# A change to a kernel

A Trainium2 kernel in raw Bass. Each change is traced through the code before it is run; then its result is given, and at the end why.

## The inputs

The reference program's inputs, by name, type and shape:

~~~text
x: float32 [2, 256, 256]
fside_BxSxS_0: float32 [2, 256, 256]
ctx_1024: float32 [2, 4096, 256]
L0_xattn_Wq: float32 [256, 256]
L0_xattn_bq: float32 [256]
L0_xattn_Wk: float32 [256, 256]
L0_xattn_bk: float32 [256]
L0_xattn_Wv: float32 [256, 256]
L0_xattn_bv: float32 [256]
L0_xattn_Wp: float32 [256, 256]
L0_xattn_bp: float32 [256]
L0_attn_q_w: float32 [256, 256]
L0_attn_q_b: float32 [256]
L0_attn_k_w: float32 [256, 256]
L0_attn_k_b: float32 [256]
L0_attn_v_w: float32 [256, 256]
L0_attn_v_b: float32 [256]
L0_attn_o_w: float32 [256, 256]
L0_attn_o_b: float32 [256]
L0_ffn_w1s: float32 [256, 1024]
L0_ffn_w2s: float32 [256, 1024]
L0_ffn_w3s: float32 [1024, 256]
L0_ffn_W1: float32 [8, 256, 1024]
L0_ffn_W2: float32 [8, 256, 1024]
L0_ffn_W3: float32 [8, 1024, 256]
L0_ffn_Wg: float32 [256, 8]
L1_xattn_w_q: float32 [256, 256]
L1_xattn_b_q: float32 [256]
L1_xattn_w_k: float32 [256, 256]
L1_xattn_b_k: float32 [256]
L1_xattn_w_v: float32 [256, 256]
L1_xattn_b_v: float32 [256]
L1_xattn_w_o: float32 [256, 256]
L1_xattn_b_o: float32 [256]
L1_attn_Wqkv: float32 [768, 256]
L1_attn_bqkv: float32 [768]
L1_attn_Wout: float32 [256, 256]
L1_attn_bout: float32 [256]
L1_attn_Wimp: float32 [1, 256]
L1_attn_bimp: float32 [1]
L1_attn_Walpha: float32 [16, 256]
L1_attn_balpha: float32 [16]
L1_attn_spike_threshold: float32 []
L1_attn_log_k: float32 [16]
L1_attn_qk_scale: float32 []
L1_ffn_W_r: float32 [256, 256]
L1_ffn_W_k: float32 [256, 256]
L1_ffn_W_v: float32 [256, 256]
L1_ffn_mu_r: float32 [256]
L1_ffn_mu_k: float32 [256]
L2_xattn_Wq: float32 [256, 256]
L2_xattn_bq: float32 [256]
L2_xattn_Aq: float32 [16, 256]
L2_xattn_Bq: float32 [256, 16]
L2_xattn_Wf: float32 [512, 256]
L2_xattn_bf: float32 [512]
L2_xattn_Af: float32 [16, 256]
L2_xattn_Bf: float32 [512, 16]
L2_xattn_Wp: float32 [256, 256]
L2_xattn_bp: float32 [256]
L2_xattn_Ap: float32 [16, 256]
L2_xattn_Bp: float32 [256, 16]
L2_attn_W_in: float32 [256, 1024]
L2_attn_conv_w: float32 [512, 1, 4]
L2_attn_conv_b: float32 [512]
L2_attn_W_x: float32 [512, 33]
L2_attn_W_dt: float32 [512, 1]
L2_attn_b_dt: float32 [512]
L2_attn_A_log: float32 [16]
L2_attn_D: float32 [512]
L2_attn_W_out: float32 [512, 256]
L2_ffn_Wg: float32 [256, 8]
L2_ffn_W1: float32 [8, 256, 1024]
L2_ffn_b1: float32 [8, 1024]
L2_ffn_W2: float32 [8, 1024, 256]
L2_ffn_b2: float32 [8, 256]
L3_xattn_q_w: float32 [256, 256]
L3_xattn_k_w: float32 [256, 256]
L3_xattn_norm_w: float32 [256]
L3_xattn_gate_w: float32 [256, 256]
L3_xattn_gate_b: float32 [256]
L3_attn_Wq: float32 [256, 512]
L3_attn_Wk: float32 [256, 512]
L3_attn_Wv: float32 [256, 512]
L3_attn_Wo: float32 [512, 256]
L3_ffn_Wq: float32 [256, 256]
L3_ffn_Wk_c: float32 [256, 64]
L3_ffn_Wv_c: float32 [256, 64]
L3_ffn_Wk: float32 [64, 256]
L3_ffn_Wv: float32 [64, 256]
L3_ffn_Wo: float32 [256, 256]
L3_ffn_W_shared_in: float32 [256, 1024]
L3_ffn_W_shared_out: float32 [512, 256]
L3_ffn_W1_shared: float32 [256, 1024]
L3_ffn_W2_experts: float32 [8, 512, 256]
L3_ffn_Wg_gate: float32 [256, 2]
L3_ffn_We_gate: float32 [256, 8]
L3_ffn_group_bias: float32 [2]
L3_ffn_expert_bias: float32 [8]
L3_ffn_norm1_w: float32 [256]
L3_ffn_norm2_w: float32 [256]
~~~

## The kernel

This version passes the check below. Parts that the changes do not touch are left out, as marked.

~~~python
from contextlib import ExitStack, contextmanager
import concourse.bass as bass
import numpy as np
from concourse import mybir
F32 = mybir.dt.float32
ACT = mybir.ActivationFunctionType
ALU = mybir.AluOpType
AX = mybir.AxisListType
P = 128
B = 2
T = 256
C = 256
# ... lines 13 to 15 left out
NTOK = B * T
TB = T // P
S = 4096
# ... lines 19 to 28 left out
def stage(nc, *names):
    es = ExitStack()
    k = nc.next_id()
    sems = [es.enter_context(nc.semaphore(f"{n}_{k}")) for n in names]
    with nc.Block() as block:
        yield (block, *sems)
    nums = [s.num for s in sems]
    run = [nums[0]]
    for n in nums[1:] + [None]:
        if n is None or n != run[-1] + 1:
            nc.gpsimd.sem_clear(range(run[0], run[-1] + 1))
            run = []
        run.append(n)
    release(nc)
    BEFORE[id(nc)] = es
# ... lines 44 to 58 left out
    def sb(self, name, shape, dt=F32):
        return self.es.enter_context(self.nc.sbuf_tensor(f"{self.prefix}_{name}", shape, dt))
# ... lines 61 to 66 left out
def load(nc, pairs, vector=None, pool_engine=None):
    vector, pool_engine = vector or [], pool_engine or []
    with stage(nc, "loaded_sp", "loaded_act", "dve_done", "pool_done") as (block, loaded_sp, loaded_act, dve_done, pool_done):
# ... lines 70 to 86 left out
        def _(gp):
            for n, one in enumerate(pool_engine):
                one().then_inc(pool_done, 1)
                gp.wait_ge(pool_done, n + 1)
def normalize(nc, K, X, xn, xnT, eps, rms=False, w=None):
    with pool(nc, f"nrm{nc.next_id()}") as p:
# ... lines 93 to 100 left out
        with stage(nc, "dve_step", "var_ready", "sd_ready", "rows_ready", "turned", "stored") as \
                (block, dve_step, var_ready, sd_ready, rows_ready, turned, stored):
            @block.vector
            def _(dve):
                step = Steps(dve, dve_step)
                for t in range(NT):
                    nc.vector.bn_stats(stats[:, t, :], X[:, t, :]).then_inc(dve_step, 1)
                step.n = NT
                dve.wait_ge(dve_step, step.n)
                for t in range(NT):
                    nc.vector.bn_aggr(mv[:, t, :], stats[:, t, :]).then_inc(dve_step, 1)
                step.n += NT
                dve.wait_ge(dve_step, step.n)
# ... lines 114 to 144 left out
def gemms(nc, K, jobs, ring=4):
    with pool(nc, f"gem{nc.next_id()}") as p:
        banks = p.ps("banks", [P, ring, 512])
        turn = [sum(1 for j in jobs[:n] if j[4] == jobs[n][4]) for n in range(len(jobs))]
        with stage(nc, "product_ready", "dve_took", "act_took", "dve_step", "act_step") as \
                (block, product_ready, dve_took, act_took, dve_step, act_step):
# ... lines 151 to 169 left out
            def _(dve):
                step = Steps(dve, dve_step)
# ... lines 172 to 208 left out
def store_parts(nc, K, jobs, SLOTS=6, pool_engine=()):
    with pool(nc, f"prt{nc.next_id()}") as p:
# ... lines 211 to 214 left out
        with stage(nc, "product_ready", "first_ready", "rest_ready", "second_ready", "third_ready", "pool_done",
# ... lines 216 to 267 left out
            def _(gp):
                for n, one in enumerate(pool_engine):
                    one().then_inc(pool_done, 1)
                    gp.wait_ge(pool_done, n + 1)
# ... lines 272 to 313 left out
def long_attention(nc, K, items, outs, scale, key_loads, next_loads, lead=2):
    N, n = len(items), items[0].units
# ... lines 316 to 328 left out
    with pool(nc, f"sta{nc.next_id()}") as p:
# ... lines 330 to 340 left out
        with stage(nc, "pool_step", "unit_ready", "max_taken", "max_ready", "max_split", "max_turned", "shifted", "probs_ready",
# ... lines 342 to 487 left out
            def _(gp):
                step = Steps(gp, pool_step)
                def divide(g):
                    gp.wait_ge(inverted, g + 1)
                    nc.gpsimd.tensor_tensor(outs[g], num[:, g % NR, :], den[:, g % NR, :], ALU.mult).then_inc(out_ready, 1)
                for h in range(N):
                    gp.wait_ge(max_ready, h + 1)
                    if h >= MR:
                        gp.wait_ge(max_turned, h - MR + 1)
                    split_maxima(nc, step, neg[:, h % 2, :], rest[:], split[:, h % MR, :, :]).then_inc(max_split, 1)
                    gp.wait_ge(max_split, h + 1)
# ... lines 499 to 502 left out
                gp.wait_ge(out_ready, N // GROUP)
def short_attention(nc, K, q, k, values, outs, scale, mask, HP=2 * D, next_loads=()):
    CHUNKS = HP // (2 * D)
    PAIRS = H // 2
    N = B * PAIRS
# ... lines 508 to 526 left out
    with pool(nc, f"sht{nc.next_id()}") as p:
# ... lines 528 to 536 left out
        with stage(nc, "pool_step", "unit_ready", "max_taken", "max_split", "max_turned", "shifted", "probs_ready",
# ... lines 538 to 653 left out
            def _(gp):
                step = Steps(gp, pool_step)
                def divide(g):
                    gp.wait_ge(inverted, g + 1)
                    nc.gpsimd.tensor_tensor(outs(g), num[:, g % NR, :], den[:, g % NR, :], ALU.mult).then_inc(out_ready, 1)
                for u in range(N):
                    gp.wait_ge(max_taken, u + 1)
                    if u >= MR:
                        gp.wait_ge(max_turned, u - MR + 1)
                    split_maxima(nc, step, neg[:, u % 2, :], rest[:], split[:, u % MR, :, :]).then_inc(max_split, 1)
                    gp.wait_ge(max_split, u + 1)
# ... lines 665 to 668 left out
                gp.wait_ge(out_ready, N // GROUP)
# ... lines 670 to 734 left out
def part_jobs(W, n_out, xT, bias, stacks, which, kc=KC, extra=None):
# ... lines 736 to 740 left out
def cross_attention(nc, K, X, arrays, specs, name):
# ... lines 742 to 745 left out
    with pool(nc, name) as p:
# ... lines 747 to 765 left out
        with turns(nc, B) as b:
# ... lines 767 to 805 left out
            with stage(nc, "kept") as (block, kept):
# ... lines 807 to 859 left out
def channel_mix(nc, K, X, arrays, specs):
    with pool(nc, "l1f") as p:
# ... lines 862 to 873 left out
        with stage(nc, "dve_step") as (block, dve_step):
            @block.vector
            def _(dve):
                step = Steps(dve, dve_step)
# ... lines 878 to 900 left out
def routed_geglu(nc, K, X, arrays, specs):
    with pool(nc, "l0f") as p:
# ... lines 903 to 923 left out
        with stage(nc, "dve_step") as (block, dve_step):
            @block.vector
            def _(dve):
                step = Steps(dve, dve_step)
# ... lines 928 to 934 left out
        def experts(e, n):
            with pool(nc, f"exp{nc.next_id()}") as p2:
                psA = p2.ps("psA", [P, 2, 512])
                psG = p2.ps("psG", [P, 2, 512])
                psY = p2.ps("psY", [P, NT, 512])
                with stage(nc, "chosen_ready", "loaded1", "loaded0", "inner_ready", "gelu_ready", "hidden_ready",
# ... lines 941 to 1005 left out
def hyperbolic_attention(nc, K, X, arrays, specs):
    NQ = 2 * H
    with pool(nc, "l1a") as p:
# ... lines 1009 to 1015 left out
        with pool(nc, "l1b") as p1:
# ... lines 1017 to 1043 left out
            with stage(nc, "dve_step", "squares_ready", "norms_ready", "space_ready", "time_ready", "act_step", "soft_ready",
                       "log_ready", "safe_ready", "rows_cleared") as \
                    (block, dve_step, squares_ready, norms_ready, space_ready, time_ready, act_step, soft_ready, log_ready,
                     safe_ready, rows_cleared):
                @block.gpsimd
                def _(gp):
# ... lines 1050 to 1064 left out
                def _(dve):
                    step = Steps(dve, dve_step)
# ... lines 1067 to 1116 left out
def hyperbolic_softmax(nc, K, b, turned, coef, spikes, v, y):
    with pool(nc, f"hyp{b}") as p:
# ... lines 1119 to 1128 left out
        with stage(nc, "unit_ready", "bank_read", "root_in", "root_ready", "sum_ready", "log_ready", "square_ready", "top_ready",
                   "exp_ready", "act_read", "y_ready", "y_copied", "dve_step", "scaled") as \
                (block, unit_ready, bank_read, root_in, root_ready, sum_ready, log_ready, square_ready, top_ready,
                 exp_ready, act_read, y_ready, y_copied, dve_step, scaled):
# ... lines 1133 to 1178 left out
            def _(dve):
                step = Steps(dve, dve_step)
# ... lines 1181 to 1214 left out
            def _(gp):
                for h in range(H):
                    gp.wait_ge(root_ready, h + 1)
                    nc.gpsimd.tensor_tensor(Dm[:, h, :], Dm[:, h, :], R[:, h, :], ALU.add).then_inc(sum_ready, 1)
                for h in range(H):
                    gp.wait_ge(log_ready, h + 1)
# ... lines 1221 to 1264 left out
def pooled_softmax(nc, K, X, xn, q2, alpha, zn, znT, cx, next_loads, NKT):
# ... lines 1266 to 1281 left out
    with pool(nc, "l3z") as p:
# ... lines 1283 to 1291 left out
        with stage(nc, "next_loaded", "unit_ready", "dve_took", "act_took", "top_step", "top_ready", "exp_ready", "h_ready",
# ... lines 1293 to 1377 left out
                        src = dst if u < SU else sc[:, i % 2, S:S + T]
                        if u < SU:
                            dve.wait_ge(act_took, taken(n, False))
                        tops_done(nc.vector.tensor_reduce(tops[:, i % 2, u:u + 1], src, AX.X, ALU.max))
                        if u == SU:
                            if i >= 2:
                                dve.wait_ge(exp_ready, i - 1)
                            tops_done(nc.vector.tensor_reduce(top[:, i % 2:i % 2 + 1], tops[:, i % 2, :], AX.X, ALU.max, negate=True))
                            nc.vector.tensor_scalar(top[:, i % 2:i % 2 + 1], top[:, i % 2:i % 2 + 1], 1.0 / 16.0, None, ALU.mult).then_inc(top_ready, 1)
                    if kind == "probs" and u == PU - 1:
                        dve.wait_ge(h_ready, i + 1)
                        dve.wait_ge(exp_ready, i + 1)
                        one, h = tot[:, i % 2:i % 2 + 1], ht[:, i % 2, :]
                        blend(nc.vector.reciprocal(one, one))
                        blend(nc.vector.scalar_tensor_tensor(out=h, in0=psH[:, i % 2, 0:C], scalar=one, in1=xn[:, i, :], op0=ALU.mult, op1=ALU.subtract))
                        blend(nc.vector.tensor_tensor(h, h, alpha[:, i, :], ALU.mult))
                        blend(nc.vector.tensor_tensor(h, h, xn[:, i, :], ALU.add))
                        nc.vector.tensor_tensor(X[:, i, :], X[:, i, :], h, ALU.add).then_inc(blended, 1)
                dve.wait_ge(blended, NT)
def state_space(nc, K, X, arrays, specs):
    DI = 2 * C
    CH = DI // P
    NS = 16
    with pool(nc, "l2s") as p:
        w = Weights(nc, p, "L2_attn", arrays, specs)
        xn = p.sb("xn", [P, NT, C])
        xnT = p.sb("xnT", [P, KC, NTOK])
        xi = p.sb("xi", [P, CH, NTOK])
        z = p.sb("z", [P, CH, NTOK])
        conv = p.sb("conv", [P, CH, NTOK])
        xs = p.sb("xs", [P, CH, NTOK])
        xp = p.sb("xp", [2 * NS + 1, NTOK])
        raw = p.sb("raw", [P, CH, NTOK])
        delta = p.sb("delta", [P, CH, NTOK])
        dx = p.sb("dx", [P, CH, NTOK])
        A = p.sb("A", [P, NS])
        yT = p.sb("yT", [P, CH, NTOK])
        normalize(nc, K, X, xn, xnT, 1e-5)
        gemms(nc, K, project_T(w["in"], DI, xnT, lambda m: vcopy(nc, xi[:, m, :]), "v")
              + project_T(w["in"][:, :, DI:], DI, xnT, lambda m: (lambda ps, step: nc.scalar.activation(z[:, m, :], ps, ACT.Silu)), "s"))
        with stage(nc, "dve_step", "conv_ready", "act_step", "act_done") as (block, dve_step, conv_ready, act_step, act_done):
            @block.vector
            def _(dve):
                step = Steps(dve, dve_step)
                for m in range(CH):
                    step(nc.vector.tensor_scalar(conv[:, m, :], xi[:, m, :], w["conv_w"][:, m, 3:4], w["conv_b"][:, m:m + 1], ALU.mult, ALU.add))
                    out, src = (x[:, m, :].rearrange("p (b t) -> p b t", b=B) for x in (conv, xi))
                    for s in range(1, 4):
                        step(nc.vector.scalar_tensor_tensor(out=out[:, :, s:T], in0=src[:, :, 0:T - s], scalar=w["conv_w"][:, m, 3 - s:4 - s],
                                                            in1=out[:, :, s:T], op0=ALU.mult, op1=ALU.add))
                dve.sem_inc(conv_ready, 1)
            @block.scalar
            def _(act):
                act.wait_ge(conv_ready, 1)
                nc.scalar.activation(xs[:], conv[:], ACT.Silu).then_inc(act_done, 1)
                nc.scalar.activation(A[:], w["A_log"], ACT.Exp).then_inc(act_done, 1)
                act.wait_ge(act_done, 2)
                nc.scalar.mul(A[:], A[:], -1.0).then_inc(act_done, 1)
                act.wait_ge(act_done, 3)
        gemms(nc, K, [(2 * NS + 1, NTOK, [(w["x"][:, m, :], xs[:, m, :]) for m in range(CH)], vcopy(nc, xp[:]), "v")])
        gemms(nc, K, [(P, NTOK, [(w["dt"][:, m * P:(m + 1) * P], xp[0:1, :])], vbias(nc, raw[:, m, :], w["b_dt"][:, m:m + 1]), "v") for m in range(CH)])
        with stage(nc, "act_step", "soft_ready", "dve_step") as (block, act_step, soft_ready, dve_step):
            @block.scalar
            def _(act):
                step = Steps(act, act_step)
                step(nc.scalar.activation(delta[:], raw[:], ACT.Abs))
                step(nc.scalar.activation(delta[:], delta[:], ACT.Exp, scale=-1.0))
                nc.scalar.activation(delta[:], delta[:], ACT.Ln, bias=K["ones"][:, 0:1]).then_inc(soft_ready, 1)
            @block.vector
            def _(dve):
                step = Steps(dve, dve_step)
                dve.wait_ge(act_step, 1)
                step(nc.vector.tensor_scalar(raw[:], raw[:], 0.0, None, ALU.max))
                dve.wait_ge(soft_ready, 1)
                step(nc.vector.tensor_tensor(delta[:], delta[:], raw[:], ALU.add))
                step(nc.vector.tensor_tensor(dx[:], delta[:], xs[:], ALU.mult))
        with pool(nc, "l2t") as p2:
            psB = p2.ps("psB", [P, 2, 512])
            psC = p2.ps("psC", [P, 2, 512])
            psY = p2.ps("psY", [P, CH, 512])
            decay = p2.sb("decay", [P, 3, NTOK])
            Bs = p2.sb("Bs", [P, 2, NTOK])
# ... lines 1460 to 1467 stand in the diff
                        if s >= 2:
                            pe.wait_ge(read_ready, (s - 1) * CH)
                            pe.wait_ge(b_copied, s - 1)
                        n = 2 * NS + 1
                        for ps, r in ((psB, 1 + s), (psC, 1 + NS + s)):
                            last = nc.tensor.matmul(ps[:, s % 2, :], K["ident"][0:n, r:r + 1].to_broadcast([n, P]), xp[:, :], start=True, stop=True)
                        last.then_inc(spread, 1)
                    spread_rows(0)
                    for s in range(NS):
                        if s + 1 < NS:
                            spread_rows(s + 1)
                        for m in range(CH):
                            i = s * CH + m
                            pe.wait_ge(read_ready, i + 1)
                            nc.tensor.matmul(psY[:, m, :], K["ident"], hc[:, i % 3, :], start=s == 0, stop=s == NS - 1).then_inc(summed, 1)
                @block.scalar
                def _(act):
# ... lines 1485 to 1491 stand in the diff
                        if i % CH == 1 and i // CH + 1 < NS:
                            copy_b(i // CH + 1)
                        if i >= 3:
                            act.wait_ge(states_ready, 2 * (i - 2))
                        nc.scalar.activation(decay[:, i % 3, :], delta[:, i % CH, :], ACT.Exp, scale=A[:, i // CH:i // CH + 1]).then_inc(decay_ready, 1)
# ... lines 1497 to 1506 stand in the diff
                            c = slice(b * T, (b + 1) * T)
                            nc.vector.tensor_tensor_scan(h[:, i % 2, c], decay[:, i % 3, c], u[:, i % 3, c], 0.0, ALU.mult, ALU.add).then_inc(states_ready, 1)
                        dve.wait_ge(states_ready, 2 * (i + 1))
                        if i >= 3:
                            dve.wait_ge(summed, i - 2)
                        nc.vector.tensor_tensor(hc[:, i % 3, :], psC[:, s % 2, :], h[:, i % 2, :], ALU.mult).then_inc(read_ready, 1)
                    dve.wait_ge(summed, N)
                    step = Steps(dve, dve_step)
                    for m in range(CH):
                        step(nc.vector.scalar_tensor_tensor(out=yT[:, m, :], in0=xs[:, m, :], scalar=w["D"][:, m:m + 1], in1=psY[:, m, :],
                                                            op0=ALU.mult, op1=ALU.add))
# ... lines 1518 to 1529 stand in the diff
        xn = p.sb("xn", [P, NT, C])
        xnT = p.sb("xnT", [P, KC, NTOK])
        W1 = [p.sb(f"W1_{i}", [P, KC, FF]) for i in range(2)]
        W2 = [p.sb(f"W2_{i}", [P, FC, C]) for i in range(2)]
        score = p.sb("score", [P, E, NT])
        rank = p.sb("rank", [P, E * NT])
        over = p.sb("over", [P, E, NT])
        same = p.sb("same", [P, E, NT])
        scores = p.sb("scores", [P, E, NTOK])
        junk = p.sb("junk", [P, 2, NTOK])
        def sources(e):
            one = bass.ds(e, 1)
            return [arrays["M1"][one].rearrange("o (k p) n -> p (o k) n", p=P), arrays["M2"][one].rearrange("o (k p) n -> p (o k) n", p=P)]
        w = Weights(nc, p, "L2_ffn", arrays, specs, zip((W1[0][:], W2[0][:]), sources(0)))
        normalize(nc, K, X, xn, xnT, 1e-5)
        gemms(nc, K, project_rows(w["gate"], E, xnT, lambda t: (lambda ps, step: nc.scalar.activation(score[:, :, t], ps, ACT.Sigmoid)), "s"))
        gemms(nc, K, [(P, NTOK, [("turn", score[:, e, t:t + 1].to_broadcast([P, P]), t * P) for t in range(NT)], scopy(nc, scores[:, e, :]), "s")
                      for e in range(E)])
        with stage(nc, "dve_step", "counted") as (block, dve_step, counted):
            @block.vector
            def _(dve):
                step = Steps(dve, dve_step)
                for n in range(E * NT):
                    e, t = n // NT, n % NT
                    if n:
                        dve.wait_ge(counted, 2 * n)
                    nc.vector.tensor_scalar(junk[:, 0, :], scores[:, e, :], score[:, e, t:t + 1], 0.0, ALU.is_gt, ALU.add,
                                            accum_out=over[:, e, t:t + 1]).then_inc(counted, 1)
                    nc.vector.scalar_tensor_tensor(out=junk[:, 1, :], in0=scores[:, e, :], scalar=score[:, e, t:t + 1], in1=w["before"][:, t, :],
                                                   op0=ALU.is_equal, op1=ALU.mult, accum_out=same[:, e, t:t + 1]).then_inc(counted, 1)
                dve.wait_ge(counted, 2 * E * NT)
                step(nc.vector.tensor_tensor(rank[:], over[:].rearrange("p e t -> p (e t)"), same[:].rearrange("p e t -> p (e t)"), ALU.add))
        rk = p.sb("rk", [P, 2 * NT])
        sc = p.sb("sc", [P, 2 * NT])
        b1 = p.sb("b1", [P, 2 * FC])
        b2 = p.sb("b2", [1, 2 * C])
        place = p.sb("place", [P, NT, P])
        placeT = p.sb("placeT", [P, NT, P])
        exT = p.sb("exT", [P, KC, P])
        hT = p.sb("hT", [P, FC, P])
        rows = p.sb("rows", [P, C])
        flat_score = score[:].rearrange("p e t -> p (e t)")
        with turns(nc, E // 2) as pair:
            e = pair * 2
            with pool(nc, "l2e") as p2:
                psX = p2.ps("psX", [P, KC, P])
                psP = p2.ps("psP", [P, NT, P])
                psH = p2.ps("psH", [P, 2, 4, P])
                psR = p2.ps("psR", [P, C])
                psY = p2.ps("psY", [P, 2, 512])
                with stage(nc, "picked", "placed", "gathered", "turned", "gathered_copied", "turned_copied", "inner_ready",
                           "gelu_ready", "rows_ready", "rows_copied", "y_ready", "y_taken", "loaded1", "loaded0") as \
                        (block, picked, placed, gathered, turned, gathered_copied, turned_copied, inner_ready,
                         gelu_ready, rows_ready, rows_copied, y_ready, y_taken, loaded1, loaded0):
                    @block.sync
                    def _(sp):
                        for dst, src in zip((W1[1][:], W2[1][:]), sources(e + 1)):
                            sp.dma_start(dst, src).then_inc(loaded1, 16)
                        sp.wait_ge(rows_ready, 1)
                        for dst, src in zip((W1[0][:], W2[0][:]), sources(e + 2)):
                            sp.dma_start(dst, src).then_inc(loaded0, 16)
                        sp.wait_ge(loaded1, 32)
                        sp.wait_ge(loaded0, 32)
                    @block.tensor
                    def _(pe):
                        for i in range(2):
                            pe.wait_ge(placed, NT * (i + 1))
                            for k in range(KC):
                                for t in range(NT):
                                    last = nc.tensor.matmul(psX[:, k, :], xn[:, t, k * P:(k + 1) * P], place[:, t, :], start=t == 0, stop=t == NT - 1)
                            last.then_inc(gathered, 1)
                            for t in range(NT):
                                last = nc.tensor.transpose(psP[:, t, :], place[:, t, :], K["ident"])
                            last.then_inc(turned, 1)
                            pe.wait_ge(gathered_copied, i + 1)
                            if i:
                                pe.wait_ge(loaded1, 32)
                            for f in range(FC):
                                if i:
                                    pe.wait_ge(gelu_ready, f // 4 * 4 + 4)
# ... lines 1610 to 1665 left out
def rope_and_groups(nc, K, X, arrays, specs):
    HID = 512
    HC = HID // P
    with pool(nc, "l3f") as p:
# ... lines 1670 to 1724 left out
        with stage(nc, "added") as (block, added):
# ... lines 1726 to 1729 left out
def group_weights(nc, p, logit, gate):
    G, EG = 2, E // 2
    names = ("gmax", "gsum", "gp", "emax", "esum", "ep", "prob", "rank", "cmp")
    shapes = ((P, NT), (P, NT), (P, NT, G), (P, NT, G), (P, NT, G), (P, NT, E), (P, NT, E), (P, NT, E), (P, NT, E))
    gmax, gsum, gp, emax, esum, ep, prob, rank, cmp = (p.sb(n, list(s)) for n, s in zip(names, shapes))
    with stage(nc, "dve_step", "shifted", "exp_ready") as (block, dve_step, shifted, exp_ready):
        @block.scalar
        def _(act):
            act.wait_ge(shifted, 2)
            nc.scalar.activation(gp[:], gp[:], ACT.Exp).then_inc(exp_ready, 1)
            nc.scalar.activation(ep[:], ep[:], ACT.Exp).then_inc(exp_ready, 1)
        @block.vector
        def _(dve):
            V = nc.vector
            step = Steps(dve, dve_step)
# ... lines 1745 to 1751 left out
            V.tensor_tensor(gp[:], logit[:, :, 0:G], each(gmax[:], G), ALU.subtract).then_inc(shifted, 1)
# ... lines 1753 to 1756 left out
            step(V.tensor_reduce(gsum[:], gp[:], AX.X, ALU.add))
            step(V.reciprocal(gsum[:], gsum[:]))
            step(V.tensor_tensor(gp[:], gp[:], each(gsum[:], G), ALU.mult))
# ... lines 1760 to 1762 left out
            step(V.tensor_tensor(emax[:, :, 1], gp[:, :, 1], gp[:, :, 0], ALU.is_gt))
            step(V.tensor_scalar(emax[:, :, 0], emax[:, :, 1], -1.0, 1.0, ALU.mult, ALU.add))
            step(V.tensor_tensor(gp[:], gp[:], emax[:], ALU.mult))
            step(V.tensor_tensor(by_group(prob), by_group(prob), each(flat(gp), EG), ALU.mult))
# ... lines 1767 to 1792 left out
def build(nc, x, out, arrays, specs, layers=None):
    with pool(nc, "top") as p:
# ... lines 1795 to 1815 left out
        with stage(nc, "stored") as (block, stored):
# ... lines 1817 to 1969 left out
def lay_out(inputs, layers=None):
    arrays, specs = {}, {}
    for name, blocks in layouts(inputs).items():
# ... lines 1973 to 1975 left out
    arrays.update(big_arrays(inputs))
# ... lines 1977 to 1986 left out
def kernel(**inputs):
# ... lines 1988 to 1992 left out
    arrays, specs = lay_out({k: _np.asarray(v) for k, v in inputs.items()})
# ... lines 1994 to 1998 left out
~~~

## The check

Each version is built for the chip and then run in the instruction-level simulator with its race detector on. The run must end, and the outputs must be finite and agree with the reference within bounds. A version can fail by a data race, a semaphore race, a deadlock, NaN or inf, wrong values, a read of memory that it has not written, or a refusal by the build. The simulator fills memory that was never written with NaN and refuses most reads of bytes that still belong to an earlier tile.

## Change 1, to the kernel above

~~~diff
--- before.py
+++ after.py
@@ -1460,8 +1460,8 @@
             u = p2.sb("u", [P, 3, NTOK])
             h = p2.sb("h", [P, 2, NTOK])
             hc = p2.sb("hc", [P, 3, NTOK])
-            with stage(nc, "spread", "b_copied", "input_ready", "decay_ready", "states_ready", "read_ready", "summed", "dve_step") as \
-                    (block, spread, b_copied, input_ready, decay_ready, states_ready, read_ready, summed, dve_step):
+            with stage(nc, "spread", "b_copied", "input_ready", "pool_input_ready", "decay_ready", "states_ready", "read_ready", "summed", "dve_step") as \
+                    (block, spread, b_copied, input_ready, pool_input_ready, decay_ready, states_ready, read_ready, summed, dve_step):
                 @block.tensor
                 def _(pe):
                     def spread_rows(s):
@@ -1485,7 +1485,8 @@
                     def copy_b(s):
                         act.wait_ge(spread, s + 1)
                         if s >= 2:
-                            act.wait_ge(input_ready, (s - 1) * CH)
+                            act.wait_ge(pool_input_ready, s - 1)
+                            act.wait_ge(input_ready, (s - 1) * (CH - 1))
                         nc.scalar.copy(Bs[:, s % 2, :], psB[:, s % 2, :]).then_inc(b_copied, 1)
                     copy_b(0)
                     for i in range(NS * CH):
@@ -1497,10 +1498,20 @@
                 @block.vector
                 def _(dve):
                     N = NS * CH
+                    def inputs(i):
+                        s, m = i // CH, i % CH
+                        dve.wait_ge(b_copied, s + 1)
+                        nc.vector.tensor_tensor(u[:, i % 3, :], Bs[:, s % 2, :], dx[:, m, :], ALU.mult).then_inc(input_ready, 1)
+                    inputs(0)
                     for i in range(N):
                         s, m = i // CH, i % CH
+                        if (i + 1) % CH != CH - 1 and i + 1 < N:
+                            inputs(i + 1)
                         dve.wait_ge(decay_ready, i + 1)
-                        dve.wait_ge(input_ready, i + 1)
+                        if m == CH - 1:
+                            dve.wait_ge(pool_input_ready, s + 1)
+                        else:
+                            dve.wait_ge(input_ready, s * (CH - 1) + m + 1)
                         if i >= 2:
                             dve.wait_ge(read_ready, i - 1)
                         for b in range(B):
@@ -1518,12 +1529,12 @@
                         step(nc.vector.tensor_tensor(yT[:, m, :], yT[:, m, :], z[:, m, :], ALU.mult))
                 @block.gpsimd
                 def _(gp):
-                    for i in range(NS * CH):
-                        s, m = i // CH, i % CH
+                    for s in range(NS):
+                        i = s * CH + CH - 1
                         gp.wait_ge(b_copied, s + 1)
-                        if i >= 3:
+                        if s:
                             gp.wait_ge(states_ready, 2 * (i - 2))
-                        nc.gpsimd.tensor_tensor(u[:, i % 3, :], Bs[:, s % 2, :], dx[:, m, :], ALU.mult).then_inc(input_ready, 1)
+                        nc.gpsimd.tensor_tensor(u[:, i % 3, :], Bs[:, s % 2, :], dx[:, CH - 1, :], ALU.mult).then_inc(pool_input_ready, 1)
         gemms(nc, K, project_rows(w["out"], C, yT, lambda t: vadd(nc, X[:, t, :], X[:, t, :]), "v", kc=CH))
 def expert_choice(nc, K, X, arrays, specs):
     with pool(nc, "l2f") as p:
~~~

### Trace

1. Hunks in the diff's order.
 - The stage gains a semaphore, `pool_input_ready`, beside `input_ready`.
 - `copy_b(s)` on the scalar queue replaces `input_ready >= (s - 1) * CH` with `pool_input_ready >= s - 1` and `input_ready >= (s - 1) * (CH - 1)`. This guards `Bs[:, s % 2, :]`.
 - The vector queue gains `inputs(i)`, which writes `u[:, i % 3, :]` from `Bs` and `dx`. It is called for 0 before the loop, then for i + 1 inside trip i when (i + 1) % CH is not CH - 1. The wait before the scans is split by m.
 - The Pool loop shrinks from 64 products to 16, one per s at i = s * CH + CH - 1. Its slot guard changes from `if i >= 3:` to `if s:`.

2. Constants. `DI = 2 * C` is 512 and `CH = DI // P` is 4. NS is 16, so N is 64. `u` is [P, 3, NTOK], three slots. Pool now makes i = 3, 7, 11, ..., 63; the vector engine makes the other 48.

3. Counts of the split waits. For i = 0, 1, 2 the vector queue waits for `input_ready` 1, 2, 3; for i = 3 it waits for `pool_input_ready` 1. For i = 4 the wait is 1 * 3 + 0 + 1 = 4, and the fourth vector product is i = 4. At the middle trip i = 30 (s = 7, m = 2) the wait is 21 + 3 = 24; vector products through 30 number 31 - 7 = 24. At i = 62 it is 45 + 3 = 48, all of them; at i = 63 `pool_input_ready` is 16, all of them. The counts are exact.

4. Does the run-ahead vector write in trip i overwrite a slot still being read? `inputs(i + 1)` uses slot (i + 1) % 3, last used by product i - 2. The scans of i - 2 are covered on this same queue by `dve.wait_ge(states_ready, 2 * (i + 1))` in trip i - 2, an explicit completion wait. For i = 5, `inputs(6)` writes slot 0, last used by Pool's product 3. Scan 3 waited for `pool_input_ready` 1, and `states_ready` 8 was waited for in trip 3. The vector side of the slot rotation is therefore ordered, including against Pool's earlier write.

5. Is a product visible to the scan that follows it on the vector queue? The Trainium skill's page "VectorE: DVE Perf Modes" says that the DRAIN does not make a same-engine read-after-write safe. Here the semaphore wait `dve.wait_ge(input_ready, s * (CH - 1) + m + 1)` stands between them. The look-ahead product i + 1 comes after product i, so the count i's wait needs cannot be supplied by the later one alone: ScalarE/VectorE queues are strict FIFO per the PSUM page.

6. `Bs` reuse. `copy_b(2)` waits for `pool_input_ready` 1 and `input_ready` 3: products 3 and 0, 1, 2, every reader of `Bs` slot 0 for s = 0. `copy_b(15)` waits for 14 and 42, every reader through s = 13. Those two waits replace the old one without a gap.

7. Pool slot guard, general trips. For s = 1, i = 7, slot 1: the previous occupant is product 4, also a vector product. The wait is `states_ready >= 2 * 5 = 10`, which scans 0 to 4 supply (two increments each). For s = 15, i = 63, slot 0: the wait is 122, scans through 60. Both cover the occupant's write too, since scan 4 or 60 runs after that product's wait.

8. Pool slot guard, first trip. For s = 0, i = 0 * 4 + 3 = 3 and slot 3 % 3 = 0. The old text had `if i >= 3:`, which at i = 3 waited for `states_ready >= 2`, both scans of product 0. The new text has `if s:`, false at s = 0. Only `gp.wait_ge(b_copied, s + 1)`, that is 1, remains. What else could order Pool's product 3 after the use of slot 0 by product 0?

9. Who writes slot 0 first: `inputs(0)` on the vector queue, after `dve.wait_ge(b_copied, 1)`. Pool's first product waits for the same `b_copied` 1 and writes the same `u[:, 0, :]`. Both become ready on one increment from `copy_b(0)`. Before the change Pool made both, with the `states_ready` wait between; now they are on two engines with no semaphore from one to the other. `input_ready` is never waited for on Pool.

10. The reader is also exposed. Scan 0 reads `u[:, 0, c]` after `decay_ready` 1 and `input_ready` 1. It waits for nothing from Pool, and Pool waits for nothing from it. The vector queue's first wait on Pool is `pool_input_ready` 1 in trip 3, long after scan 0. So both write against write and write against read on slot 0 lie unordered. This holds on every schedule, whatever the timing. If Pool lands in between, scan 0 takes product 3; if Pool lands first, scan 3 takes product 0 instead.

11. Remaining places: deadlock. `inputs(4)` in trip 3 needs `b_copied` 2, from `copy_b(1)` in the scalar trip 1, needing `spread` 2, which `spread_rows(1)` gives early. In general, trip 4s + 3 needs `copy_b(s + 1)`, which needs products only through s - 1, while its `spread_rows(s + 1)` needs `read_ready` 4s; all precede. Pool at 4s + 3 needs scans through 4s, and the vector queue waits for it only at 4s + 3. No cycle appears.

12. Legality. The new vector product has SBUF inputs `Bs` and `dx` and SBUF output, full 128 partitions in F32, so both inputs start in one quadrant. No tile grows, and the stage takes one semaphore more. `pool_input_ready` is incremented only by Pool, and its last value is waited for by the vector queue in trip 63 before the stage ends; `input_ready` 48 likewise in trip 62.

13. Weighing. Counts, `Bs` reuse, progress and legality close. The one fault is the missing guard at s = 0: Pool's write of product 3 into slot 0 has no order with the vector engine's write of product 0 or with scan 0's reads. Wrong values are only possible, depending on timing, while the unordered accesses exist on every schedule, so the race detector is expected to stop the run there first, as a data race on `u`.

Verdict before the run: it fails with a data race (chance of passing: 3 in 100).

### Result

The version failed with a data race.

~~~text
RaceCondition: Single-core race (core 0)
WRITE(l2t_u) without proper synchronization with prior op WRITE(l2t_u) which is DVE instruction #1673, but this WRITE is only synchronized with DVE instructions through #1672.
Prior Instruction I-13996 : DVE TensorTensor wait:S[b_copied_13614]>=1 out=[dt.float32@l2t_u_set:[[1536, 128], [1, 512]]] in=[dt.float32@l2t_Bs_set:[[1024, 128], [1, 512]], dt.float32@l2s_dx_set:[[2048, 128], [1, 512]]] op=AluOpType.mult  update:S[input_ready_13614]++1
Current Instruction I-14618 :  PL TensorTensor wait:S[b_copied_13614]>=1 out=[dt.float32@l2t_u_set:[[1536, 128], [1, 512]]] in=[dt.float32@l2t_Bs_set:[[1024, 128], [1, 512]], dt.float32@l2s_dx_set+1536:[[2048, 128], [1, 512]]] op=AluOpType.mult  update:S[pool_input_ready_13614]++1
~~~

## Trying a fix

Steps 8 to 10 found this fault. Prior I-13996 is the DVE write of product 0; current I-14618 is Pool's product 3, since `dx` offset 1536 is 3 * 512. Pool waits only for `b_copied` 1. Dropping `if s:` restores the wait for `states_ready` 2.

~~~diff
--- before.py
+++ after.py
@@ -1533,6 +1533,5 @@
                         i = s * CH + CH - 1
                         gp.wait_ge(b_copied, s + 1)
-                        if s:
-                            gp.wait_ge(states_ready, 2 * (i - 2))
+                        gp.wait_ge(states_ready, 2 * (i - 2))
                         nc.gpsimd.tensor_tensor(u[:, i % 3, :], Bs[:, s % 2, :], dx[:, CH - 1, :], ALU.mult).then_inc(pool_input_ready, 1)
         gemms(nc, K, project_rows(w["out"], C, yT, lambda t: vadd(nc, X[:, t, :], X[:, t, :]), "v", kc=CH))
~~~

At s = 0 the wait is 2 * (3 - 2) = 2, both scans of product 0, and those scans follow the DVE's wait for `input_ready` 1, so write and reads of slot 0 precede Pool's write. Scan 0 needs nothing from Pool, whose first product is needed only in trip 3, so no cycle arises. Later trips keep their counts. A second fault hidden behind the first is the remaining, small risk. Chance of passing: 95 in 100.

The patched version passed the check.

The pass confirms that the one wait closes the reported race and leaves no other fault that the check finds; the patched version was not run on a chip. The patch cures the fault: Pool's product 3 now follows both scans of product 0. The overlap of product 3 with product 0 and its scans, which it takes away, was the fault itself. The split of 48 and 16 products stays whole, and the printed lines show no second place to mend.

## Why change 1 failed

Rule, from the code and borne out by the runs: when two engines write one slot, semaphore waits, explicit drains or a barrier must order the later write, directly or through another engine, after the earlier write and after the last read of the earlier contents. Before the change `if i >= 3:` held product 3 behind both scans of product 0, and Pool made every product itself.

A chip is exposed too: by the Trainium skill's "Trainium Architecture — The Big Picture", engines run in parallel and unsynchronised access to one memory is a real hazard. Neither version was run on one, so wrong numbers there were not observed.

The trace in hindsight. The verdict before the run was right. Step 8 decided it by putting s = 0 into both guards, and step 9 then named the exact pair in the message. Recounted, and they hold: 48 vector and 16 Pool products, the waits 24 at i = 30 and 48 at i = 62, Pool's 10 and 122, and `copy_b(15)`'s 14 and 42. The result settles the write-against-write pair. The write against scan 0's read in step 10 follows from the code but is not named by the message. The clean readings of `Bs` reuse in step 6 and of progress in step 11 fit the patched version's pass, since the patch leaves the `copy_b` waits unchanged and its added wait needs only scan 0, which waits for nothing from Pool.

To carry over. When part of a rotating buffer's products moves to another engine, put each engine's first trip into its slot guard: an index that now starts at CH - 1 may land on a slot the other engine has already filled, so a skip of the first trip is safe only where nobody used the slot before or where another wait, an explicit drain or a barrier already orders the write after that use.
